# A change to a kernel

A Trainium2 kernel in raw Bass for eight cores. Each change is traced through the code before it is run; then its result is given, and at the end why.

## The inputs

From the reference program:

~~~python
kernel_name = 'mk_conv_seq_d4_conv_nchw512_r2_236206'
~~~

The reference program's inputs, by name, type and shape, before any split over the cores:

~~~text
x: float32 [8, 256, 32, 32]
L0_conv_gn_w: float32 [256]
L0_conv_gn_b: float32 [256]
L0_conv_wq: float32 [256, 256]
L0_conv_bq: float32 [256]
L0_conv_wk: float32 [256, 256]
L0_conv_bk: float32 [256]
L0_conv_wv: float32 [256, 256]
L0_conv_bv: float32 [256]
L0_conv_wp: float32 [256, 256]
L0_conv_bp: float32 [256]
L1_conv_gn_gamma: float32 [256]
L1_conv_gn_beta: float32 [256]
L1_conv_wq: float32 [256, 256]
L1_conv_bq: float32 [256]
L1_conv_wk: float32 [256, 256]
L1_conv_bk: float32 [256]
L1_conv_wv: float32 [256, 256]
L1_conv_bv: float32 [256]
L1_conv_wp: float32 [256, 256]
L1_conv_bp: float32 [256]
L2_conv_Wq: float32 [32, 256]
L2_conv_bq: float32 [32]
L2_conv_Wk: float32 [32, 256]
L2_conv_bk: float32 [32]
L2_conv_Wv: float32 [256, 256]
L2_conv_bv: float32 [256]
L2_conv_gamma: float32 [1]
L3_conv_w_proj: float32 [256, 768]
L3_conv_b_proj: float32 [768]
L3_conv_w_out: float32 [256, 256]
L3_conv_b_out: float32 [256]
~~~

## The kernel

This version passes the check below. Parts that the changes do not touch are left out, as marked.

~~~python
from contextlib import ExitStack
import concourse.bass as bass
from concourse import mybir
F32 = mybir.dt.float32
F32R = mybir.dt.float32r
ALU = mybir.AluOpType
ACT = mybir.ActivationFunctionType
AX_X = mybir.AxisListType.X
CORES = 8
P = 128
C = 256
CT = C // P
N = 1024
NT = N // P
CH = 512
NCH = N // CH
TCH = CH // P
GROUPS = 32
GN_EPS = 1e-6
D = 32
H = 8
HG = P // D
NG = H // HG
ST = 3 * D
SCALE_C = float(C) ** -0.5
SCALE_D = float(D) ** -0.5
DMA = 16
VW = C + 2
BLK = NG * NCH
STEPS3 = BLK * NT
RING3 = 3
PB3 = 5
PAIRS = HG * TCH
SINGLES = NCH * PAIRS
STEP_MAX = SINGLES // NT
LEAD = 4
MAX_FIRST = 4
PV_BANK, DEN_BANK, MAX_BANK = 3, 4, 5
MAX_BANKS = 3
# ... lines 40 to 47 stand in the diff
LAG = (2, 2, 3)
EARLY2 = {5: ((0, range(0, 3)),), 6: ((0, range(3, 6)),), 7: ((0, range(6, 8)), (1, range(0, 8)))}
SMALL = {}
for _l in range(2):
    for _name in ("gn_w", "gn_b", "bq", "bk", "bv", "bp"):
        SMALL[_l, _name] = (len(SMALL) * CT, CT)
_at = len(SMALL) * CT
for _key, _width in (((2, "bv"), CT), ((2, "gamma"), 1), ((2, "bq"), 1), ((2, "bk"), 1), ((3, "b"), 3 * NG), ((3, "b_out"), CT)):
# ... lines 56 to 58 left out
def build(nc, x, consts, small_dram, w_gn, w2, w3, out):
    ctx = ExitStack()
    with ctx:
# ... lines 62 to 67 left out
        banks = ctx.enter_context(nc.psum_tensor("banks", [P, 8, CH], F32))
        xa = sb("xa", [P, CT, N])
        h = sb("h", [P, CT, N])
        h_hi, h_lo = sb("h_hi", [P, CT, N], F32R), sb("h_lo", [P, CT, N], F32R)
# ... lines 72 to 93 left out
        w_qkv3 = [sb(f"w_qkv3_{s}", [P, 3, CT, C], F32R) for s in ("hi", "lo")]
# ... lines 95 to 97 left out
        ident, gmean = ident_mean[:, 0, :], ident_mean[:, 1, :]
        dev_mean = sb("dev_mean", [P, P])
# ... lines 100 to 103 left out
        t_b = sb("t_b", [P, 2])
        out_b = sb("out_b", [P, CT])
        def col(l, name):
            at, width = SMALL[l, name]
# ... lines 108 to 119 left out
        qk3 = [[(split_at[4 * g + 2 * part], split_at[4 * g + 2 * part + 1]) for part in range(2)] for g in range(NG)]
# ... lines 121 to 133 left out
        consts_loaded, small_loaded, x_loaded = sem("consts_loaded"), sem("small_loaded"), sems("x_loaded", CT)
        wqk_loaded, wvp_loaded, w2_loaded, w3_loaded, out_w_loaded = sems("wqk_loaded", 2), sems("wvp_loaded", 2), sem("w2_loaded"), sem("w3_loaded"), sem("out_w_loaded")
        ones_set, set_for_pool, bq_wide_set = sem("ones_set"), sem("set_for_pool"), sem("bq_wide_set")
        uw_made, vw_made, u_bias_made = (sems(n, 2) for n in ("uw_made", "vw_made", "u_bias_made"))
        uw_hi_done, uw_lo_done, vw_hi_done, vw_lo_done = (sems(n, 2) for n in ("uw_hi_done", "uw_lo_done", "vw_hi_done", "vw_lo_done"))
        u_bias_done, o_bias_made, o_bias_done = (sems(n, 2) for n in ("u_bias_done", "o_bias_made", "o_bias_done"))
        out_b_made, out_b_done = sem("out_b_made"), sem("out_b_done")
        gamma_done, ob2_done = sem("gamma_done"), sem("ob2_done")
        w2_hi, w2_lo, w3_hi, w3_lo = sem("w2_hi"), sem("w2_lo"), sem("w3_hi"), sem("w3_lo")
        chain = sem("chain")
        stats_made = sem("stats_made")
        dev_mean_set, bk_placed, t_bias_made = sem("dev_mean_set"), sem("bk_placed"), sem("t_bias_made")
# ... lines 146 to 149 left out
        hi_done, lo_done = sems("hi_done", 4), sems("lo_done", 4)
# ... lines 151 to 154 left out
        acc_made, x_new = sems("acc_made", 3), sems("x_new", 3)
        unit_made, unit_hi, unit_full, unit_lo = sem("unit_made"), sem("unit_hi"), sem("unit_full"), sem("unit_lo")
        stacked, pool_stacked, ones_placed = sems("stacked", len(STACKS)), sem("pool_stacked"), sem("ones_placed")
        first_made, first_done = sem("first_made"), sem("first_done")
        max3_made, max3_done, head_max_made, rows_made, rows_done = (sem(n) for n in ("max3_made", "max3_done", "head_max_made", "rows_made", "rows_done"))
        rows_placed = sems("rows_placed", BLK)
# ... lines 161 to 163 left out
        def tile(t):
            return slice(t * P, (t + 1) * P)
        def chunk(ch):
            return slice(ch * CH, (ch + 1) * CH)
        def pair(first):
            return banks[:, first:first + 2, :].rearrange("p a n -> p (a n)")
        def value_banks(j2):
            return 4 + 2 * (j2 % 2)
        def turned_half(part, it, half):
            return turned[:, it // TCH, part, half * TCH:(half + 1) * TCH, tile(it % TCH)]
        def turn_bank(half):
            return banks[:, 4 + half, :].rearrange("p (j n) -> p j n", n=P)
        def halves_turned(it, half):
            return NCH * it + half + 1
# ... lines 178 to 195 stand in the diff
            return probs3[PB3 - 1][:, k % HG, :]
        def stack_of(kind, g, ch):
            n = [k == kind and of == g and ch in chunks for k, of, chunks in STACKS].index(True)
            return stacked[n], 3 * DMA * (HG - POOL_HEADS if n == POOL_STACK else HG)
        def unit_index(kind, g, ch):
            return UNITS.index((kind, g, ch))
        RING = []
        for _s in range(STEPS3):
            if _s % NT == ROWS_AT + 1 and _s // NT + 1 < BLK:
                RING.append(("rows", _s // NT + 1, 0))
            RING += [("score", _s, hd) for hd in range(HG)]
        def ring(*use):
            n = RING.index(use)
            return n, banks[:, RING_BANK[n], :]
# ... lines 210 to 223 stand in the diff
            return banks[:, MAX_BANK + 1 + t, :]
        def rows_turned(n):
            return (ring3_full, ring("rows", n, 0)[0] + 1) if n else (rows_made, 1)
        def rows_copied(n):
            return (ring3_free, ring("rows", n, 0)[0] + 1) if n else (rows_done, 1)
        def sum_pairs(s):
            return range((s - SUM_AT) // 2, (s - SUM_AT) // 2 + 1) if s >= SUM_AT and s % 2 == 0 else range(0)
        def stack(eng, n, of_group, done):
            kind, g, chunks = STACKS[n]
            part = "qk".index(kind)
            lo_row, at = (2, 1)[part], slice(chunks[0] * CH, (chunks[-1] + 1) * CH)
            eng.wait_ge(unit_lo, qk_before(unit_index(kind, g, chunks[-1]) + 1))
            for hd in of_group:
                for r in range(3):
                    src = qk3[g][part][r == lo_row][D * hd:D * (hd + 1), at]
                    dst = stacks[g][part][D * r:D * (r + 1), chunks[0]:chunks[-1] + 1, hd, :]
                    src = src.rearrange("p (c n) -> p c n", n=CH)
                    eng.dma_start(dst.bitcast(F32), src.bitcast(F32)).then_inc(done, DMA)
        block = ctx.enter_context(nc.Block())
        @block.sync
        def _(sp):
            for t in range(CT):
                sp.dma_start(xa[:, t, :], x[:, t, :]).then_inc(x_loaded[t], DMA)
            for a in range(2):
                sp.dma_start(raw_qk[0][:, a, :, 0:C], w_gn[0][:, a]).then_inc(wqk_loaded[0], DMA)
            sp.dma_start(raw_vp[0], w_gn[0][:, 2:4]).then_inc(wvp_loaded[0], DMA)
            sp.wait_ge(x_loaded[CT - 1], DMA)
            sp.wait_ge(wqk_loaded[0], 2 * DMA)
            for a in range(2):
                sp.dma_start(raw_qk[1][:, a, :, 0:C], w_gn[1][:, a]).then_inc(wqk_loaded[1], DMA)
            sp.dma_start(raw_vp[1], w_gn[1][:, 2:4]).then_inc(wvp_loaded[1], DMA)
            sp.dma_start(raw2, w2).then_inc(w2_loaded, DMA)
            sp.dma_start(raw3, w3[:, 0:3]).then_inc(w3_loaded, DMA)
            sp.dma_start(out_w[:, :, :], w3[:, 3]).then_inc(out_w_loaded, DMA)
            def place_rows(n):
                sp.wait_ge(*rows_copied(n))
                dst = stacks[n // NCH][0][ST:ST + 1, n % NCH, :, :].rearrange("p h (t q) -> p (h t) q", q=P)
# ... lines 261 to 268 stand in the diff
                place_rows(n)
            for ch in range(NCH):
                for t in range(CT):
                    sp.wait_ge(out_done, CT * ch + t + 1)
                    sp.dma_start(out[:, t, chunk(ch)], xa[:, t, chunk(ch)]).then_inc(stored, DMA)
            sp.wait_ge(stored, DMA * NCH * CT)
        @block.tensor
        def _(pe):
            mm = nc.tensor.matmul
            def mm3(dst, lhs, rhs, first, last):
                for n, (i, j) in enumerate(((0, 0), (0, 1), (1, 0))):
                    ins = mm(dst, lhs[i], rhs[j], start=first and n == 0, stop=last and n == 2)
                return ins
            def halves(both, *at):
                return [b[at] for b in both]
            full = slice(0, P)
            h_both, u_both, v_both = (h_hi, h_lo), (u_hi, u_lo), (v_hi, v_lo)
            def make_u_weights(l):
                pe.wait_ge(wqk_loaded[l], 2 * DMA)
# ... lines 288 to 290 left out
                for t in range(CT):
                    for m in range(CT):
                        ins = mm(banks[:, UW_BANKS[t], 0:VW], wq[l][:, m, tile(t)], wk[l][:, m, :], start=m == 0, stop=m == CT - 1)
                    ins.then_inc(uw_made[l], 1)
            def make_v_weights(l, t):
                if t == 0:
                    pe.wait_ge(wvp_loaded[l], DMA)
                for m in range(CT):
                    ins = mm(banks[:, VW_BANK, t * C:(t + 1) * C], wv[l][:, m, tile(t)], wp[l][:, m, :], start=m == 0, stop=m == CT - 1)
                ins.then_inc(vw_made[l], 1)
            def make_u_bias(l):
                for t in range(CT):
                    for m in range(CT):
                        ins = mm(banks[:, BIAS_BANK, BIAS + t:BIAS + t + 1], wk[l][:, m, tile(t)], col(l, "bq")[:, m:m + 1], start=m == 0, stop=m == CT - 1)
                ins.then_inc(u_bias_made[l], 1)
            def make_t_biases():
                pe.wait_ge(bq_wide_set, 2)
                for l in range(2):
                    for m in range(CT):
                        ins = mm(banks[:, BIAS_BANK, T_BIAS + l:T_BIAS + l + 1], bq_wide[:, l, m, :], col(l, "bk")[:, m:m + 1], start=m == 0, stop=m == CT - 1)
                ins.then_inc(t_bias_made, 1)
            def make_o_bias(l):
                pe.wait_ge(v_lo_done[l], 4)
                for t in range(CT):
                    for m in range(CT):
                        ins = mm(banks[:, O_BIAS_BANK, t:t + 1], wp[l][:, m, tile(t)], col(l, "bv")[:, m:m + 1], start=m == 0, stop=m == CT - 1)
                ins.then_inc(o_bias_made[l], 1)
            def make_out_bias():
                pe.wait_ge(out_w_loaded, DMA)
                pe.wait_ge(v_lo_done[2], 1)
                for t in range(CT):
                    for g in range(NG):
                        ins = mm(banks[:, VW_BANK, t:t + 1], out_w[:, g, tile(t)], col(3, "b")[:, 2 * NG + g:2 * NG + g + 1], start=g == 0, stop=g == NG - 1)
                ins.then_inc(out_b_made, 1)
            def group_mean(l):
                pe.wait_ge(mv_made[l], CT)
                pe.wait_ge(dev_mean_set, 1)
                mm(banks[:, DMEAN_BANK, 0:CT], dev_mean[:, :], mv[:, :, 0], start=True, stop=True).then_inc(dmean_made, 1)
                mm(banks[:, GMEAN_BANK, 0:CT], gmean, mv[:, :, 0], start=True, stop=True).then_inc(gmean_made, 1)
                mm(banks[:, GVAR_BANK, 0:CT], gmean, mv[:, :, 1], start=True, stop=False)
            def group_variance(l):
                pe.wait_ge(gvar_in, l + 1)
                mm(banks[:, GVAR_BANK, 0:CT], gmean, vv[:, :], start=False, stop=True).then_inc(gvar_made, 1)
            def convolve_u(l, k):
# ... lines 335 to 338 left out
                if l < 2:
                    if k == 3:
                        pe.wait_ge(vw_lo_done[l], 1)
                    for t in range(CT):
                        pe.wait_ge(hi_done[l], CT * ch + t + 1)
                        for i in range(2):
                            mm(banks[:, k, :], u_w[i][:, t, tile(which)], h_hi[:, t, chunk(ch)], start=t == 0 and i == 0, stop=False)
                    for t in range(CT):
                        pe.wait_ge(lo_done[l], CT * ch + t + 1)
                        ins = mm(banks[:, k, :], u_w[0][:, t, tile(which)], h_lo[:, t, chunk(ch)], start=False, stop=t == CT - 1)
                else:
                    for t in range(CT):
                        pe.wait_ge(lo_done[l], CT * ch + t + 1)
                        ins = mm3(banks[0:ST, k, :], halves(qk_w2, full, which, t), halves(h_both, full, t, chunk(ch)), t == 0, t == CT - 1)
                ins.then_inc(u_made[l], 1)
            def convolve_u_first(l):
                parts = [(which, t) for t in range(CT) for which in range(2)]
                for which, t in parts:
                    pe.wait_ge(uw_hi_done[l], t + 1)
                    pe.wait_ge(hi_done[l], t + 1)
# ... lines 359 to 362 left out
                for which, t in parts:
                    pe.wait_ge(lo_done[l], t + 1)
# ... lines 365 to 367 left out
            def convolve_values(l, j2):
# ... lines 369 to 372 left out
                if j2 == 1 and l:
                    pe.wait_ge(x_new[l - 1], CT * NCH)
                if j2 == 1 and l < 2:
                    pe.wait_ge(u_bias_done[l], 1)
# ... lines 377 to 386 left out
            def scores(l, it):
# ... lines 388 to 391 left out
                for half in range(NCH):
                    dst = banks[:, 2 * (it % 2) + half, :]
# ... lines 394 to 399 left out
            def turn(l, it):
                pe.wait_ge(p_done[l], it + 1)
                for half in range(NCH):
                    if it == 0:
                        pe.wait_ge(v_lo_done[l], 3)
                    else:
                        pe.wait_ge(turned_lo[l], halves_turned(it - 1, half))
# ... lines 407 to 409 left out
            def weigh(l, ch, mt, keys, tiles=(0, TCH)):
                at = slice(tiles[0] * P, tiles[1] * P)
                if keys[0] == 0:
                    if ch == 0 and mt == 1 and l < 2:
                        pe.wait_ge(o_bias_done[l], 1)
                    if mt == 0:
                        pe.wait_ge(turned_lo[l], halves_turned(TCH * ch + tiles[1] - 1, NCH - 1))
                    if ch == 0:
                        pe.wait_ge(v_lo_done[l], NT // 2)
                    else:
                        pe.wait_ge(x_new[l], mt + 1)
                for jt in keys:
                    ins = mm3(banks[:, 6 + mt, at], halves(v_both, full, jt, tile(mt)), [turned[:, ch, part, jt, at] for part in range(2)],
                              jt == 0, jt == NT - 1)
                if keys[-1] == NT - 1 and tiles[1] == TCH:
                    ins.then_inc(acc_made[l], 1)
            def attend(l):
                all_keys, early, late = range(NT), range(NT // 2), range(NT // 2, NT)
                if l < 2:
                    convolve_u_first(l)
# ... lines 430 to 435 stand in the diff
                    convolve_values(l, 1)
                else:
                    for k in range(4):
                        convolve_u(l, k)
                    convolve_values(l, 0)
# ... lines 441 to 462 left out
                else:
                    turn(l, NT - 3)
                    weigh(l, 0, 0, early, (2, TCH))
                    turn(l, NT - 2)
                    weigh(l, 0, 0, late, (2, TCH))
                    turn(l, NT - 1)
                    weigh(l, 0, 1, all_keys, (2, TCH))
                if l < 2:
                    weigh(l, 1, 0, all_keys)
                    weigh(l, 1, 1, all_keys)
            def keep_busy(count):
                for _ in range(count):
# ... lines 475 to 485 stand in the diff
            make_u_bias(0)
            attend(0)
            make_u_weights(1)
            group_mean(1)
            group_variance(1)
            for t in range(CT):
                make_v_weights(1, t)
# ... lines 493 to 541 stand in the diff
            def turn_max3(n):
                pe.wait_ge(head_max_made, n + 1)
                if n:
                    pe.wait_ge(ring3_free, ring_before(ring("rows", n, 0)[0]))
                mm(row_bank(n), head_max[:, n, :], ident, start=True, stop=True).then_inc(rows_turned(n)[0], 1)
            def score3(s, hd):
                n = s // NT
# ... lines 549 to 556 stand in the diff
                            pe.wait_ge(*stack_of("k", 0, key_chunk))
                    pe.wait_ge(ones_placed, g + 1)
                    pe.wait_ge(rows_placed[n], DMA)
                use, dst = ring("score", s, hd)
                before = ring_before(use)
                if before:
                    pe.wait_ge(ring3_free, before)
                if use == four_from:
                    pe.wait_ge(max3_done, (BLK - 1) * SINGLES)
                mm(dst, stacks[g][1][0:ST + 1, jt // TCH, hd, tile(jt % TCH)], stacks[g][0][0:ST + 1, ch, hd, :], start=True, stop=True).then_inc(ring3_full, 1)
            def weigh3(s):
                n, jt = s // NT, s % NT
# ... lines 569 to 571 left out
                if jt == 0 and n:
                    pe.wait_ge(pv3_copied, n)
                for hd in range(HG):
                    ins = mm(banks[D * hd:D * (hd + 1), PV_BANK, :], v3[:, jt, (n // NCH * HG + hd) * D:(n // NCH * HG + hd + 1) * D],
                             probs3[s % PB3][:, hd, :], start=jt == 0, stop=jt == NT - 1)
                ins.then_inc(pv3_made, 1)
            def add_denominators(s, first, last):
                for hd in range(HG):
                    ins = mm(banks[D * hd:D * (hd + 1), DEN_BANK, :], ones[:, :], probs3[s % PB3][:, hd, :], start=first, stop=last)
                return ins
# ... lines 582 to 587 stand in the diff
                ins.then_inc(sum3_used, 1)
            def project(ch, t, groups):
                pe.wait_ge(heads_div, groups[-1] * NCH + ch + 1)
                if ch:
                    pe.wait_ge(out_done, t + 1)
                elif t == 0:
                    pe.wait_ge(max3_done, (BLK - 1) * SINGLES)
                for group in groups:
                    ins = mm(proj_bank(t), out_w[:, group, tile(t)], heads[:, group, chunk(ch)], start=group == 0, stop=group == NG - 1)
                if groups[-1] == NG - 1:
                    ins.then_inc(proj_made, 1)
# ... lines 599 to 617 stand in the diff
            for c in range(maxima_before(0)):
                row_max3(c)
            for s in range(STEPS3):
                n, jt = s // NT, s % NT
                maxima = list(maxima_by(s))
                for hd in range(HG):
                    score3(s, hd)
                    for c in maxima[hd:hd + 1]:
                        row_max3(c)
                for c in maxima[HG:]:
                    row_max3(c)
                if s:
                    weigh3(s - 1)
                for k in sum_pairs(s):
# ... lines 632 to 647 stand in the diff
        def _(act):
            run = nc.scalar.activation
            act.dma_start(small[:, :], small_dram).then_inc(small_loaded, DMA)
            act.dma_start(ident_mean[:, :, :], consts).then_inc(consts_loaded, DMA)
            def split_u_weights(l, tiles=range(CT)):
                for t in tiles:
# ... lines 654 to 663 left out
            def normalise(l, ch):
                for t in range(CT):
                    act.wait_ge(norm_made[l], t + 1)
                    run(h_hi[:, t, chunk(ch)], xa[:, t, chunk(ch)], ACT.Identity, bias=gn_t[:, t:t + 1], scale=gn_s[:, t:t + 1]).then_inc(hi_done[l], 1)
            def split_input(l, ch, tiles=range(CT)):
                for t in tiles:
                    act.wait_ge(x_new[l - 1], CT * ch + t + 1)
                    run(h_hi[:, t, chunk(ch)], xa[:, t, chunk(ch)], ACT.Copy).then_inc(hi_done[l], 1)
            def split_u(l, k):
                which, ch = k % 2, k // 2
                act.wait_ge(u_made[l], k + 1)
                if l < 2:
                    if k == 0:
                        act.wait_ge(u_bias_done[l], 1)
                    run(u_hi[:, which, chunk(ch)], banks[:, k, :], ACT.Identity, bias=u_b[:, l, which:which + 1]).then_inc(u_hi_done[l], 1)
                else:
                    run((q2, k2)[which][:, chunk(ch)], banks[0:ST, k, :], ACT.Identity, bias=col(2, ("bq", "bk")[which])[0:ST, :]).then_inc(u_hi_done[l], 1)
            def split_values(l, j2):
                act.wait_ge(v_made[l], j2 + 1)
                first = value_banks(j2)
                run(v_hi[:, 2 * j2:2 * j2 + 2, :], banks[:, first:first + 2, 0:C], ACT.Copy).then_inc(v_hi_done[l], 1)
            def exps(l, it):
                act.wait_ge(bias_set[l], it + 1)
                if it >= PB:
                    act.wait_ge(turn_made[l], halves_turned(it - PB, NCH - 1))
                run(probs[:, it % PB, :], pair(2 * (it % 2)), ACT.Exp, bias=bias[:, it:it + 1], scale=SCALE_C if l < 2 else 1.0,
                    accum_out=den[:, it:it + 1]).then_inc(exp_done[l], 1)
            def split_turned(l, it):
                for half in range(NCH):
                    act.wait_ge(turn_made[l], halves_turned(it, half))
                    run(turned_half(0, it, half), turn_bank(half), ACT.Copy).then_inc(turned_hi[l], 1)
# ... lines 695 to 747 left out
            def unit_high(n):
                kind, g, at = UNITS[n]
# ... lines 750 to 752 left out
                else:
                    part = "qk".index(kind)
                    run(qk3[g][part][0][:, chunk(at)], unit_bank(n), ACT.Identity, bias=col(3, "b")[:, part * NG + g:part * NG + g + 1]).then_inc(unit_hi, 1)
            def unit_entire(n):
                kind, g, at = UNITS[n]
# ... lines 758 to 762 left out
                run(unit_whole(k), unit_bank(n), ACT.Identity, bias=col(3, "b")[:, part * NG + g:part * NG + g + 1]).then_inc(unit_full, 1)
            def copy_rows(n):
                act.wait_ge(*rows_turned(n))
                if n >= 2:
                    act.wait_ge(rows_placed[n - 2], DMA)
                run(max_rows[n % 2], row_bank(n), ACT.Copy, scale=-1.0).then_inc(rows_copied(n)[0], 1)
            def exp3(s):
                if s == PB3 - 1:
                    act.wait_ge(unit_lo, qk_before(len(UNITS)))
                if s >= PB3:
                    before = s - PB3
                    act.wait_ge(pv3_made, before + 1)
                    if before % 2:
                        act.wait_ge(sum3_done, before // 2 + 1)
                    else:
                        act.wait_ge(sum3_used, before // 2 + 1)
                for hd in range(HG):
                    use, src = ring("score", s, hd)
                    act.wait_ge(ring3_full, use + 1)
                    run(probs3[s % PB3][:, hd, :], src, ACT.Exp, scale=SCALE_D).then_inc(ring3_free, 1)
# ... lines 783 to 799 left out
            for s in range(STEPS3):
                n, jt = s // NT, s % NT
                exp3(s)
                if jt == 0 and n:
                    copy_heads(n - 1)
                if jt == ROWS_AT and n + 1 < BLK:
                    copy_rows(n + 1)
        @block.gpsimd
        def _(pool):
            tt = nc.gpsimd.tensor_tensor
            pool.wait_ge(set_for_pool, 1)
# ... lines 811 to 821 stand in the diff
                    tt(rden[:, it:it + 1], den[:, it:it + 1], neg_one[:, :], ALU.pow).then_inc(rden_done[l], 1)
                    pool.wait_ge(rden_done[l], it + 1)
                    tt(probs[:, it % PB, :], probs[:, it % PB, :], rden[:, it:it + 1].to_broadcast([P, N]), ALU.mult).then_inc(p_done[l], 1)
            for l in range(3):
                if l < 2:
                    pool.wait_ge(ve_made, l + 1)
                    tt(rstd[:, :], ve[:, :], neg_half[:, :], ALU.pow).then_inc(rstd_made, 1)
                if l == 0:
                    pool.wait_ge(w2_loaded, DMA)
                    tt(gamma_wv, raw_v2, col(2, "gamma").to_broadcast([P, CT * C]), ALU.mult).then_inc(gamma_done, 1)
# ... lines 832 to 836 left out
            def unit_low(n):
                kind, g, at = UNITS[n]
# ... lines 839 to 841 left out
                pool.wait_ge(unit_full, qk_before(n) + 1)
                tt(lo[:, chunk(at)], unit_whole(qk_before(n)), hi[:, chunk(at)].bitcast(F32), ALU.subtract).then_inc(unit_lo, 1)
# ... lines 844 to 846 left out
            pool.wait_ge(hi_done[3], CT + 1)
            tt(h_lo[:, 0, chunk(1)], xa[:, 0, chunk(1)], h_hi[:, 0, chunk(1)].bitcast(F32), ALU.subtract).then_inc(lo_done[3], 1)
# ... lines 849 to 852 left out
            pool.wait_ge(unit_lo, qk_before(len(UNITS)))
            for g in range(1, NG):
                place_ones(g)
            def sum_pair(k):
# ... lines 857 to 859 left out
                tt(both, both, other, ALU.add).then_inc(sum3_done, 1)
            def divide_heads(n):
                pool.wait_ge(inverted, (DIVIDE_PARTS - 1) * (n + 1))
                pool.wait_ge(pv3_copied, n + 1)
                tt(heads[:, n // NCH, chunk(n % NCH)], heads_raw, rden3[:, :], ALU.mult).then_inc(heads_div, 1)
# ... lines 865 to 869 left out
        def _(dve):
            tt, ts, stt = nc.vector.tensor_tensor, nc.vector.tensor_scalar, nc.vector.scalar_tensor_tensor
# ... lines 872 to 881 left out
            def statistics(ch, tiles=range(CT)):
                for t in tiles:
                    nc.vector.bn_stats(stats[:, t, ch, :], xa[:, t, chunk(ch)]).then_inc(stats_made, 1)
            def normalise(l):
                dve.wait_ge(stats_made, (l + 1) * CT * NCH)
# ... lines 887 to 896 left out
                for t in range(CT):
                    stt(out=gn_t[:, t:t + 1], in0=gm[:, t:t + 1], scalar=gn_s[:, t:t + 1], in1=col(l, "gn_b")[:, t:t + 1],
                        op0=ALU.mult, op1=ALU.subtract, reverse1=True).then_inc(norm_made[l], 1)
                dve.wait_ge(norm_made[l], CT)
            def split_normalised(l, ch):
                for t in range(CT):
                    ts(h[:, t, chunk(ch)], xa[:, t, chunk(ch)], gn_s[:, t:t + 1], gn_t[:, t:t + 1], ALU.mult, ALU.add).then_inc(h_made[l], 1)
                if l == 0 and ch == 0:
                    split_u_weights(0)
                for t in range(CT):
                    part = ch * CT + t + 1
                    dve.wait_ge(h_made[l], part)
                    dve.wait_ge(hi_done[l], part)
                    tt(h_lo[:, t, chunk(ch)], h[:, t, chunk(ch)], h_hi[:, t, chunk(ch)].bitcast(F32), ALU.subtract).then_inc(lo_done[l], 1)
            def split_input(l, ch, tiles=range(CT)):
                for t in tiles:
                    dve.wait_ge(hi_done[l], ch * CT + t + 1)
                    tt(h_lo[:, t, chunk(ch)], xa[:, t, chunk(ch)], h_hi[:, t, chunk(ch)].bitcast(F32), ALU.subtract).then_inc(lo_done[l], 1)
            def split_u_weights(l):
                for t in range(CT):
# ... lines 917 to 931 stand in the diff
                tt(o_b[:, l, :], banks[:, O_BIAS_BANK, 0:CT], col(l, "bp"), ALU.add).then_inc(o_bias_done[l], 1)
            def keep_out_bias():
                dve.wait_ge(out_b_made, 1)
                tt(out_b[:, :], banks[:, VW_BANK, 0:CT], col(3, "b_out"), ALU.add).then_inc(out_b_done, 1)
            def split_u(l, k):
                which, ch = k % 2, k // 2
                dve.wait_ge(u_hi_done[l], k + 1)
                if l < 2:
                    stt(out=u_lo[:, which, chunk(ch)], in0=banks[:, k, :], scalar=u_b[:, l, which:which + 1],
                        in1=u_hi[:, which, chunk(ch)].bitcast(F32), op0=ALU.add, op1=ALU.subtract).then_inc(u_lo_done[l], 1)
                else:
                    rows = (slice(2 * D, 3 * D), slice(D, 2 * D))[which]
                    low = u_hi[rows, which, chunk(ch)]
                    stt(out=low, in0=banks[rows, k, :], scalar=col(2, ("bq", "bk")[which])[rows, :], in1=low.bitcast(F32),
                        op0=ALU.add, op1=ALU.subtract).then_inc(u_lo_done[l], 1)
            def split_values(l, j2):
                first = value_banks(j2)
                dve.wait_ge(v_hi_done[l], j2 + 1)
                if l < 2:
                    ts(t_row[:, 2 * j2:2 * j2 + 2].unsqueeze(2), banks[:, first:first + 2, C:C + 1], t_b[:, l:l + 1], None, ALU.add).then_inc(t_made[l], 1)
                tt(v_lo[:, 2 * j2:2 * j2 + 2, :], banks[:, first:first + 2, 0:C], v_hi[:, 2 * j2:2 * j2 + 2, :].bitcast(F32), ALU.subtract).then_inc(v_lo_done[l], 1)
            def row_maximum(l, it):
                at = slice(it, it + 1)
                dve.wait_ge(s_made[l], it + 1)
                if l == 2:
                    nc.vector.tensor_reduce(bias[:, at], pair(2 * (it % 2)), AX_X, ALU.max, negate=True).then_inc(bias_set[l], 1)
                else:
# ... lines 959 to 961 left out
                    stt(out=bias[:, at], in0=full_max[:, at], scalar=t_row[:, at], in1=neg_scale[:, :], op0=ALU.subtract, op1=ALU.mult).then_inc(bias_set[l], 1)
            def split_turned(l, it):
                for half in range(NCH):
                    dve.wait_ge(turned_hi[l], halves_turned(it, half))
                    tt(turned_half(1, it, half), turn_bank(half), turned_half(0, it, half).bitcast(F32), ALU.subtract).then_inc(turned_lo[l], 1)
            def finish(l, ch, mt):
                dve.wait_ge(acc_made[l], ch * CT + mt + 1)
                stt(out=xa[:, mt, chunk(ch)], in0=banks[:, 6 + mt, :], scalar=o_b[:, l, mt:mt + 1], in1=xa[:, mt, chunk(ch)],
                    op0=ALU.add, op1=ALU.add).then_inc(x_new[l], 1)
# ... lines 971 to 1009 left out
            for t in range(CT):
                dve.wait_ge(x_loaded[t], DMA)
                for ch in range(NCH):
                    statistics(ch, [t])
            dve.wait_ge(small_loaded, DMA)
# ... lines 1015 to 1019 left out
            dve.wait_ge(x_new[0], CT)
# ... lines 1021 to 1023 left out
            tt(qk_w2[1].rearrange("p a t c -> p (a t c)"), raw_qk2, qk_w2[0].rearrange("p a t c -> p (a t c)").bitcast(F32), ALU.subtract).then_inc(w2_lo, 1)
            dve.wait_ge(w2_hi, 2)
            tt(v_w2[1].rearrange("p t c -> p (t c)"), gamma_wv, v_w2[0].rearrange("p t c -> p (t c)").bitcast(F32), ALU.subtract).then_inc(w2_lo, 1)
            for t in range(CT):
                finish(0, 1, t)
                dve.wait_ge(x_new[0], CT + t + 1)
# ... lines 1030 to 1036 left out
            for part in range(3):
                dve.wait_ge(w3_hi, part + 1)
                tt(w_qkv3[1][:, part], raw3[:, part], w_qkv3[0][:, part].bitcast(F32), ALU.subtract).then_inc(w3_lo, 1)
# ... lines 1040 to 1045 left out
            def row_max3(c):
                n, m = 1 + c // SINGLES, c % SINGLES
                dve.wait_ge(max3_made, c + 1)
                nc.vector.tensor_reduce(half_max[:, n % 2, m // NCH, m % NCH:m % NCH + 1], max_bank(c), AX_X, ALU.max).then_inc(max3_done, 1)
                if m == SINGLES - 1:
                    dve.wait_ge(max3_done, c + 1)
                    join_halves(n)
            def join_halves(n):
                nc.vector.tensor_reduce(head_max[:, n, :], half_max[:, n % 2, :, :], AX_X, ALU.max).then_inc(head_max_made, 1)
            def first_maxima(half, t):
# ... lines 1056 to 1062 stand in the diff
                        dve.wait_ge(sum3_used, (n + 1) * (NT // 2))
                    else:
                        dve.wait_ge(den3_made, 1)
                    if n:
                        dve.wait_ge(heads_div, n)
                    nc.vector.transpose(rden3[:, :], banks[:, DEN_BANK, :]).then_inc(inverted, 1)
# ... lines 1069 to 1074 left out
            def divide_last():
                n = BLK - 1
                dve.wait_ge(inverted, (DIVIDE_PARTS - 1) * BLK)
                dve.wait_ge(pv3_made, STEPS3)
                tt(heads[:, n // NCH, chunk(n % NCH)], banks[:, PV_BANK, :], rden3[:, :], ALU.mult).then_inc(heads_div, 1)
            def add_projection(ch, t):
                dve.wait_ge(proj_made, ch * CT + t + 1)
                stt(out=xa[:, t, chunk(ch)], in0=proj_bank(t), scalar=out_b[:, t:t + 1], in1=xa[:, t, chunk(ch)],
                    op0=ALU.add, op1=ALU.add).then_inc(out_done, 1)
# ... lines 1084 to 1088 left out
            dve.wait_ge(lo_done[3], CT + 1)
            split_input(3, 1, [1])
            first_maxima(0, 3)
            for t in range(TCH):
                first_maxima(1, t)
            dve.wait_ge(first_done, 2 * NCH * TCH)
# ... lines 1095 to 1097 left out
            for s in range(STEPS3):
                n, jt = s // NT, s % NT
                maxima = list(maxima_by(s))
                for c in maxima[0:2]:
                    row_max3(c)
                if n and 0 <= jt - DIVIDE_AT < DIVIDE_PARTS - 1:
# ... lines 1104 to 1114 stand in the diff
    import numpy as np
    import concourse.bacc as bacc
    from concourse.bass_utils import run_bass_kernel_spmd
    inputs = {name: np.asarray(a) for name, a in inputs.items()}
    nc = bacc.Bacc("TRN2", target_bir_lowering=False, num_devices=1, dynamic_dma_scratch_size=1024)
    def tiles(w):
# ... lines 1121 to 1152 left out
~~~

## The check

Each version is built for the chip and then run in the instruction-level simulator with its race detector on. The run must end, and the outputs must be finite and agree with the reference within bounds. A version can fail by a data race, a semaphore race, a deadlock, NaN or inf, wrong values, a read of memory that it has not written, or a refusal by the build. The simulator fills memory that was never written with NaN and refuses most reads of bytes that still belong to an earlier tile. The race detector takes semaphore waits and drains, with what follows from them, as order. Queue order serves between TensorE's matmuls and transposes, except in the row-tile case below; on another engine it does not order a compute instruction's write after an earlier compute instruction's read, whatever the distance. It also counts as data races, when nothing orders them, two engines on one PSUM bank and 32-partition quadrant, reads included; two matmuls from different row tiles of one tiling mode into one bank and quadrant; and two Pool instructions in which different Q7 cores both read or both write the same 16 partitions, the cores being counted from each operand's start partition. A wait on an engine's compute instruction covers its earlier compute instructions. Most reads of SBUF or PSUM bytes last written under another tensor's name are refused, padding included.

## Change 1, to the kernel above

~~~diff
--- before.py
+++ after.py
@@ -40,8 +40,7 @@
 SUM_AT = 4
 DIVIDE_AT = 3
 DIVIDE_PARTS = 4
-ROWS_AT = 4
-PROJ_AT = 7
+ROWS_AT = 5
 STACKS = [("q", 0, (0,)), ("k", 0, (0,)), ("k", 0, (1,)), ("q", 0, (1,)), ("k", 1, (0, 1)), ("q", 1, (0, 1))]
 POOL_STACK = 3
 POOL_HEADS = 2
@@ -178,18 +177,20 @@
         UW_BANKS, VW_BANK = (5, 3), 4
         BIAS_BANK, BIAS, T_BIAS = 6, 8, 10
         DMEAN_BANK, GMEAN_BANK, GVAR_BANK = 1, 2, 7
-        FILLER_BANK, FILLERS = 3, (27, 5, 3)
+        FILLER_BANK, FILLERS = 3, (35, 3)
         O_BIAS_BANK = 7
-        UNITS = [("q", 0, 0), ("k", 0, 0), ("v", 0, 0), ("v", 0, 1), ("k", 0, 1), ("q", 0, 1),
-                 ("q", 1, 0), ("k", 1, 0), ("v", 0, 2), ("v", 0, 3), ("k", 1, 1), ("q", 1, 1)]
-        UNIT_BANKS = (0, 1, 6, 7)
+        UNITS = [("q", 0, 0), ("k", 0, 0), ("k", 0, 1), ("q", 0, 1), ("v", 0, 0), ("v", 0, 1),
+                 ("v", 0, 2), ("v", 0, 3), ("k", 1, 0), ("q", 1, 0), ("k", 1, 1), ("q", 1, 1)]
+        UNIT_BANKS = (0, 1, 0, 1, 0, 1, 0, 1, 0, 1, 7, 4)
         BESIDE = 2
-        LATE = 1
-        FIRST_BANK = 2
-        START3 = [("unit", 2), ("unit", 3), ("unit", 4), ("unit", 5), ("first", 0), ("unit", 6), ("first", 1), ("unit", 7), ("first", 2),
-                  ("unit", 8), ("first", 3), ("unit", 9), ("unit", 10)]
+        LATE = 3
+        FIRST_BANKS = (2, 4, 0, 2, 4, 0, 2, 4, 6, 2, 4, 6, 2, 4, 6, 2)
         def unit_bank(n):
-            return banks[:, UNIT_BANKS[n % len(UNIT_BANKS)], :]
+            return banks[:, UNIT_BANKS[n], :]
+        def unit_before(n):
+            return max((k for k in range(n) if UNIT_BANKS[k] == UNIT_BANKS[n]), default=None)
+        def first_pair(half, t, at):
+            return FIRST_BANKS[NCH * (half * TCH + t) + at // 2]
         def qk_before(n):
             return sum(kind != "v" for kind, _, _ in UNITS[:n])
         def unit_whole(k):
@@ -210,14 +211,16 @@
         def ring_before(use):
             return max((n + 1 for n in range(use) if RING_BANK[n] == RING_BANK[use]), default=0)
         def maxima_before(s):
-            return min(MAX_FIRST + (STEP_MAX + 2) * s, STEP_MAX * (s + LEAD), (BLK - 1) * SINGLES)
+            return min(MAX_FIRST + (STEP_MAX + 1) * s, STEP_MAX * (s + LEAD), (BLK - 1) * SINGLES)
         def maxima_by(s):
             return range(maxima_before(s), maxima_before(s + 1))
         WIDE_FROM = min(s for s in range(STEPS3) if maxima_before(s) == (BLK - 1) * SINGLES) + 1
         four_from = RING.index(("score", WIDE_FROM, 0))
         RING_BANK = [n % RING3 if n < four_from else (MAX_BANK, 0, 1, 2)[(n - four_from) % 4] for n in range(len(RING))]
+        def max_bank_number(c):
+            return MAX_BANK + c % MAX_BANKS
         def max_bank(c):
-            return banks[:, MAX_BANK + c % MAX_BANKS, :]
+            return banks[:, max_bank_number(c), :]
         def row_bank(n):
             return (ring("rows", n, 0)[1] if n else banks[:, PV_BANK, :])[0:PAIRS, 0:P]
         def proj_bank(t):
@@ -261,8 +264,8 @@
                 sp.dma_start(dst.bitcast(F32), max_rows[n % 2].bitcast(F32)).then_inc(rows_placed[n], DMA)
             for n in range(POOL_STACK):
                 stack(sp, n, range(HG), stacked[n])
+            place_rows(0)
             stack(sp, POOL_STACK, range(POOL_HEADS, HG), stacked[POOL_STACK])
-            place_rows(0)
             for n in range(POOL_STACK + 1, len(STACKS)):
                 stack(sp, n, range(HG), stacked[n])
             for n in range(1, BLK):
@@ -430,6 +433,7 @@
                     if l == 0:
                         for t in range(CT):
                             make_v_weights(0, t)
+                        make_t_biases()
                     for k in range(2, 4):
                         convolve_u(l, k)
                     convolve_values(l, 0)
@@ -475,11 +479,9 @@
                     mm(banks[:, FILLER_BANK, :], filler[:, 0:P], filler, start=True, stop=True)
             pe.wait_ge(filler_set, 1)
             keep_busy(FILLERS[0])
-            make_t_biases()
-            keep_busy(FILLERS[1])
             pe.wait_ge(consts_loaded, DMA)
             group_mean(0)
-            keep_busy(FILLERS[2])
+            keep_busy(FILLERS[1])
             group_variance(0)
             make_u_weights(0)
             pe.wait_ge(small_loaded, DMA)
@@ -493,49 +495,64 @@
             make_u_bias(1)
             attend(1)
             attend(2)
-            def convolve3(n):
+            def convolve3(n, tiles=range(CT)):
                 kind, g, at = UNITS[n]
                 dst = unit_bank(n)
-                pe.wait_ge(lo_done[3], CT * ((at if kind != "v" else at // 2) + 1))
-                if n == 0:
-                    pe.wait_ge(w3_lo, 3)
-                if BESIDE <= n < 2 * BESIDE:
-                    pe.wait_ge(x_new[2], CT + 1 + n - BESIDE)
-                if n >= 4:
-                    if UNITS[n - 4][0] == "v":
-                        pe.wait_ge(unit_hi, n - 3)
-                    else:
-                        pe.wait_ge(unit_full, qk_before(n - 3))
+                ch = at if kind != "v" else at // 2
+                if tiles[0] == 0:
+                    if n == 0:
+                        pe.wait_ge(w3_lo, 3)
+                    if n == BESIDE:
+                        pe.wait_ge(first_done, NCH * (TCH - 1))
+                    before = unit_before(n)
+                    if before is not None:
+                        if UNITS[before][0] == "v":
+                            pe.wait_ge(unit_hi, before + 1)
+                        else:
+                            pe.wait_ge(unit_full, qk_before(before + 1))
                 if kind == "v":
+                    pe.wait_ge(lo_done[3], CT * (ch + 1))
                     for e in range(2):
                         for t in range(CT):
                             ins = mm3(dst[:, e * C:(e + 1) * C], halves(h_both, full, t, tile(2 * at + e)), halves(w_qkv3, full, 2, t), t == 0, t == CT - 1)
                 else:
-                    for t in range(CT):
-                        ins = mm3(dst, halves(w_qkv3, full, "qk".index(kind), t, tile(g)), halves(h_both, full, t, chunk(at)), t == 0, t == CT - 1)
-                ins.then_inc(unit_made, 1)
+                    w_both = halves(w_qkv3, full, "qk".index(kind))
+                    for t in tiles:
+                        pe.wait_ge(hi_done[3], CT * ch + t + 1)
+                        for i in range(2):
+                            mm(dst, w_both[i][:, t, tile(g)], h_hi[:, t, chunk(at)], start=t == 0 and i == 0, stop=False)
+                        pe.wait_ge(lo_done[3], CT * ch + t + 1)
+                        ins = mm(dst, w_both[0][:, t, tile(g)], h_lo[:, t, chunk(at)], start=False, stop=t == CT - 1)
+                if tiles[-1] == CT - 1:
+                    ins.then_inc(unit_made, 1)
             def first_maxima(half, t):
                 pe.wait_ge(unit_hi, 1 + unit_index("k", 0, half))
-                if half or t:
-                    pe.wait_ge(first_done, NCH * (half * TCH + t))
+                group = half * TCH + t
+                if group:
+                    pe.wait_ge(first_done, NCH * group - 1)
+                if group == 1:
+                    pe.wait_ge(unit_full, BESIDE)
                 for hd in range(HG):
                     rows = slice(D * hd, D * (hd + 1))
-                    ins = mm(banks[:, FIRST_BANK + hd, :], qk3[0][0][0][rows, tile(t)], qk3[0][1][0][rows, chunk(half)], start=True, stop=True)
+                    ins = mm(banks[:, first_pair(half, t, hd) + hd % 2, :], qk3[0][0][0][rows, tile(t)], qk3[0][1][0][rows, chunk(half)], start=True, stop=True)
                     if hd % 2:
                         ins.then_inc(first_made, 1)
             def row_max3(c):
                 n, m = 1 + c // SINGLES, c % SINGLES
                 hd, t, half = m // (NCH * TCH), m // NCH % TCH, m % NCH
                 g, ch = n // NCH, n % NCH
+                by_pool = STACKS[POOL_STACK] == ("q", g, (ch,))
+                if m == (POOL_HEADS * NCH * TCH if by_pool else 0):
+                    pe.wait_ge(*stack_of("q", g, ch))
                 if m == 0:
-                    pe.wait_ge(*stack_of("q", g, ch))
-                    pe.wait_ge(pool_stacked, 3 * POOL_HEADS * DMA)
+                    if by_pool:
+                        pe.wait_ge(pool_stacked, 3 * POOL_HEADS * DMA)
                     for key_chunk in range(NCH):
                         pe.wait_ge(*stack_of("k", g, key_chunk))
                 if c == 0:
                     pe.wait_ge(first_done, 2 * NCH * TCH)
-                    pe.wait_ge(unit_hi, len(UNITS))
-                    pe.wait_ge(unit_full, qk_before(len(UNITS)))
+                if max_bank_number(c) == UNIT_BANKS[len(UNITS) - 2] and c < MAX_BANKS:
+                    pe.wait_ge(unit_full, qk_before(len(UNITS) - 1))
                 if c >= MAX_BANKS:
                     pe.wait_ge(max3_done, c - MAX_BANKS + 1)
                 mm(max_bank(c), stacks[g][0][0:ST, ch, hd, tile(t)], stacks[g][1][0:ST, half, hd, :], start=True, stop=True).then_inc(max3_made, 1)
@@ -549,8 +566,7 @@
                 g, ch, jt = n // NCH, n % NCH, s % NT
                 if jt == 0 and hd == 0:
                     if n == 0:
-                        pe.wait_ge(unit_full, qk_before(len(UNITS)))
-                        pe.wait_ge(unit_hi, len(UNITS))
+                        pe.wait_ge(unit_full, qk_before(len(UNITS) - 2))
                         pe.wait_ge(first_done, 2 * NCH * TCH)
                         pe.wait_ge(*stack_of("q", 0, 0))
                         for key_chunk in range(NCH):
@@ -582,6 +598,8 @@
             def denominators(k):
                 n, at = k // (NT // 2), k % (NT // 2)
                 pe.wait_ge(sum3_done, k + 1)
+                if k == 0:
+                    pe.wait_ge(unit_full, qk_before(len(UNITS)))
                 if at == 0 and n:
                     pe.wait_ge(inverted, (DIVIDE_PARTS - 1) * (n - 1) + 1)
                 ins = add_denominators(2 * k, at == 0, at == NT // 2 - 1)
@@ -599,19 +617,23 @@
             weigh(2, 1, 0, range(NT // 2))
             for n in range(BESIDE):
                 convolve3(n)
-            weigh(2, 1, 0, range(NT // 2, NT))
+            weigh(2, 1, 0, range(NT // 2, 6))
             first_maxima(0, 0)
+            weigh(2, 1, 0, range(6, NT))
+            first_maxima(0, 1)
             weigh(2, 1, 1, range(3))
-            first_maxima(0, 1)
-            weigh(2, 1, 1, range(3, 6))
             first_maxima(0, 2)
-            weigh(2, 1, 1, range(6, NT))
+            weigh(2, 1, 1, range(3, NT))
             first_maxima(0, 3)
-            for what, n in START3:
-                if what == "unit":
-                    convolve3(n)
-                else:
-                    first_maxima(1, n)
+            convolve3(2)
+            convolve3(3, range(1))
+            first_maxima(1, 0)
+            convolve3(3, range(1, CT))
+            for t in range(1, TCH):
+                convolve3(3 + t)
+                first_maxima(1, t)
+            for n in range(3 + TCH, len(UNITS) - LATE):
+                convolve3(n)
             turn_max3(0)
             for n in range(len(UNITS) - LATE, len(UNITS)):
                 convolve3(n)
@@ -632,16 +654,15 @@
                     denominators(k)
                 if jt == ROWS_AT and n + 1 < BLK:
                     turn_max3(n + 1)
-                if n == BLK - 1 and jt == PROJ_AT:
-                    for t in range(CT):
-                        project(0, t, range(NG))
-            for t in range(CT):
-                project(1, t, range(1))
+            project(0, 0, range(NG))
             denominators(STEPS3 // 2 - 2)
             add_denominators(STEPS3 - 2, False, False)
             pe.wait_ge(ring3_free, ring("score", STEPS3 - 1, HG - 1)[0] + 1)
             add_denominators(STEPS3 - 1, False, True).then_inc(den3_made, 1)
             weigh3(STEPS3 - 1)
+            project(0, 1, range(NG))
+            for t in range(CT):
+                project(1, t, range(1))
             for t in range(CT):
                 project(1, t, range(1, NG))
         @block.scalar
@@ -811,11 +832,11 @@
             pool.wait_ge(small_loaded, DMA)
             for l in range(2):
                 nc.gpsimd.tensor_copy(wk[l][:, :, C:VW], col(l, "bk").unsqueeze(2).to_broadcast([P, CT, VW - C])).then_inc(bk_placed, 1)
+            pool.wait_ge(consts_loaded, DMA)
+            tt(dev_mean[:, :], ident, gmean, ALU.subtract).then_inc(dev_mean_set, 1)
             for l in range(2):
                 tt(bq_wide[:, l, :, :], ones[:, 0:1].unsqueeze(2).to_broadcast([P, CT, P]), col(l, "bq").unsqueeze(2).to_broadcast([P, CT, P]),
                    ALU.mult).then_inc(bq_wide_set, 1)
-            pool.wait_ge(consts_loaded, DMA)
-            tt(dev_mean[:, :], ident, gmean, ALU.subtract).then_inc(dev_mean_set, 1)
             def attend(l):
                 for it in range(NT):
                     pool.wait_ge(exp_done[l], it + 1)
@@ -917,15 +938,15 @@
                     dve.wait_ge(uw_hi_done[l], t + 1)
                     tt(u_w[1][:, t, :], banks[:, UW_BANKS[t], 0:C], u_w[0][:, t, :].bitcast(F32), ALU.subtract).then_inc(uw_lo_done[l], 1)
             def split_v_weights(l):
+                if l == 0:
+                    dve.wait_ge(t_bias_made, 1)
+                    nc.vector.tensor_copy(t_b[:, :], banks[:, BIAS_BANK, T_BIAS:T_BIAS + 2])
                 dve.wait_ge(vw_hi_done[l], 1)
                 for t in range(CT):
                     tt(v_w[1][:, t, C:VW], banks[:, UW_BANKS[t], C:VW], v_w[0][:, t, C:VW].bitcast(F32), ALU.subtract)
                 tt(v_w[1][:, :, 0:C], banks[:, VW_BANK, :].rearrange("p (t c) -> p t c", t=CT), v_w[0][:, :, 0:C].bitcast(F32), ALU.subtract).then_inc(vw_lo_done[l], 1)
             def keep_u_bias(l):
                 dve.wait_ge(u_bias_made[l], 1)
-                if l == 0:
-                    dve.wait_ge(t_bias_made, 1)
-                    nc.vector.tensor_copy(t_b[:, :], banks[:, BIAS_BANK, T_BIAS:T_BIAS + 2])
                 nc.vector.tensor_copy(u_b[:, l, :], banks[:, BIAS_BANK, BIAS:BIAS + CT]).then_inc(u_bias_done[l], 1)
             def keep_o_bias(l):
                 dve.wait_ge(o_bias_made[l], 1)
@@ -1056,7 +1077,8 @@
                 of_heads = half_max[:, 0, :, half].rearrange("p (h t) -> p h t", h=HG)
                 for at in range(0, HG, 2):
                     dve.wait_ge(first_made, NCH * (half * TCH + t) + at // 2 + 1)
-                    nc.vector.tensor_reduce(of_heads[:, at:at + 2, t], banks[:, FIRST_BANK + at:FIRST_BANK + at + 2, :], AX_X, ALU.max).then_inc(first_done, 1)
+                    first = first_pair(half, t, at)
+                    nc.vector.tensor_reduce(of_heads[:, at:at + 2, t], banks[:, first:first + 2, :], AX_X, ALU.max).then_inc(first_done, 1)
             def invert_denominators(n, part):
                 if part == 0:
                     if n < BLK - 1:
@@ -1104,11 +1126,11 @@
                     invert_denominators(n - 1, jt - DIVIDE_AT)
                 for c in maxima[2:]:
                     row_max3(c)
-            for t in range(CT):
-                add_projection(0, t)
+            add_projection(0, 0)
             for part in range(DIVIDE_PARTS - 1):
                 invert_denominators(BLK - 1, part)
             divide_last()
+            add_projection(0, 1)
             for t in range(CT):
                 add_projection(1, t)
 def kernel(**inputs):
~~~

### Trace

1. Hunks in order.
 - Constants: `ROWS_AT` 4 to 5, `PROJ_AT` gone.
 - Banks: `FILLERS`, `UNITS` order, `UNIT_BANKS`, `LATE` 3, and `FIRST_BANKS` in place of `FIRST_BANK`/`START3`.
 - `maxima_before` slope 6 to 5; `max_bank_number` new.
 - SP: `place_rows(0)` ahead of stack 3.
 - PE: `make_t_biases` moved into `attend(0)`; `convolve3` gains `tiles` and per-tile waits; `first_maxima`, `row_max3`, `score3`, `denominators` get new waits; the start of layer 3 and the projections are reordered.
 - Pool: `dev_mean` before `bq_wide`.
 - DVE: the `t_b` copy moves to `split_v_weights`; first-maxima banks change; projections are reordered.

2. Constants. HG=4, TCH=4, NT=8, SINGLES=32, STEP_MAX=4, BLK=4, STEPS3=32. `maxima_before(s)` = min(4+5s, 4(s+4), 96): 4 at s=0, 34 at 6, 72 at 14, 96 at 20. Block n=1 needs 32 maxima before `turn_max3(1)` at the end of s=5, and 34 are issued. Block 2 at s=13 needs 64 and has 72. Block 3 at s=21 needs 96 and has 96. The ring puts "rows" at `ROWS_AT + 1`, before step 6's scores, matching PE and ACT order. WIDE_FROM is 21, and its first score waits `max3_done` 96. This closes.

3. First-maxima banks. Pairs p0..p15 start at 2,4,0,2,4,0,2,4,6,2,4,6,2,4,6,2, and each covers two banks. Group g waits `first_done` ≥ 2g-1, so pairs 0..2g-2 are read. Each reuse is three pairs back: p2g reuses 2g-3 and p2g+1 reuses 2g-2. Group 1 reuses p0 (wait 1), group 4's p9 reuses p6 (wait 7), and group 7's p15 reuses p12 (wait 13). These close. Row tiles of a pair go to different banks (`+ hd % 2`), and a later row tile in the same bank follows a DVE read, so there is no row-tile clash.

4. Could p2 in banks 0-1 meet units 0 and 1? `if group == 1: pe.wait_ge(unit_full, BESIDE)` waits 2, and `unit_hi` 2 is waited above it. Unit 2 in bank 0 waits `first_done` ≥ 6, so p5 (banks 0-1) is read. Half 1 never uses bank 0.

5. Could p8 (banks 6-7) meet `finish(2,1,*)`? The `x_new` wait was removed. Unit 2 is ("k",0,1) and waits `lo_done[3]` 4. That follows `hi_done` 4, which follows ACT's wait on `x_new[2]` 4. Both accumulator banks are read by then.

6. Unit trips. PE issues 0, 1, 2, 3 (tile 0), 3 (tile 1), 4, 5, 6, 7, 8, then the turn, then 9, 10, 11. The split unit 3 increments `unit_made` only in its second part. Between its parts only banks 6, 7, 2 and 3 are written, so bank 1's bits stay as they were. Units 4..9 wait for their bank's predecessor through `unit_before` (unit 8 waits `unit_hi` 7 for v unit 6). Units 10 (bank 7) and 11 (bank 4) have no predecessor unit. `turn_max3(0)` waits `head_max_made` 1, which follows DVE's wait on all 16 `first_done`. This closes.

7. Later users of those banks. `qk_before(10)` is 6, so `score3(0)` waits for units 8 and 9 to leave banks 0 and 1. v units 4..7 were evacuated before units 6..9 began, by the bank waits, so `v3` is covered too. c=2 is bank 7 and waits `unit_full` 7. `denominators(0)` in bank 4 waits 8. This relies on ACT doing high before entire; those loop lines are left out.

8. Could the new `unit_full` wait deadlock? Group 1 needs ACT's `unit_entire(0)` and `(1)` before `acc_made` 4, so ACT must not put them behind its split of chunk 1 tile 1. The ACT order stands in left-out lines, so no fault is shown. On DVE, group 2 needs `first_done` 3 before `acc_made` 4, where the old code already needed 4 there. Nothing tighter is printed for DVE.

9. `weigh(2,1,0)` in ranges 4..5 and 6..7: only the second ends at 7 and increments `acc_made`. `weigh(2,1,1)` is likewise in 0..2 and 3..7. Turn banks 4-5 are free before `first_maxima(0,0)`, because the first weigh waits `turned_lo` 16. Unit 0's earlier start on `hi_done` alone is safe for bank 0, since `turn` waited `p_done` 8, after the exps.

10. Stacks. For n=1 `by_pool` is true: m=0 waits `pool_stacked` for heads 0 and 1, and m=16 is hd=2, which waits SP's share. Other blocks wait at m=0. `place_rows(0)` earlier on SP needs `rows_done`; PE's path to the turn reads `qk3`, not the stacks, so there is no cycle. It writes row 96 of chunk 0, while stack 3 writes rows below 96 of chunk 1.

11. Projection. `project(0,0)` waits `heads_div` 3 and `max3_done` 96, then DVE adds it. PE then makes the denominators and `weigh3(31)`; DVE inverts, `divide_last`, and `add_projection(0,1)`. `project(1,1,range(1))` waits `out_done` 2, given by that add, whose `proj_made` 2 is issued before it. Final group 1 waits `heads_div` 4. Counts 1..4 of `proj_made` match. The order is acyclic.

12. T bias. `bq_wide_set` 2 still comes from Pool. The `t_b` copy precedes `vw_lo_done[0]` on DVE, and `convolve_u` k=3 waits that, so the values' write to bank 6 and the later read of `t_b` are ordered. Does `keep_u_bias(0)` reading bank 6 columns 8-9 now overlap PE's write of columns 10-11? It used to wait `t_bias_made`. The Trainium skill says the PSUM bank is what collides, not the address. PE before `make_t_biases` waits `lo_done[0]` 2 from DVE, which covers the copy if DVE issues `keep_u_bias(0)` before that split. Its call is in left-out lines. This stays open as a possible bank race, not shown.

13. Forecast: every printed bank handover closes. The riskiest new access that can be closed is p8 in banks 6-7, closed by unit 2's `pe.wait_ge(lo_done[3], CT * ch + t + 1)`. Two doubts hang on unseen order: `keep_u_bias(0)` against `make_t_biases` (a race), then ACT's `unit_entire` (a deadlock). With no fault shown, a pass is forecast.

Verdict before the run: it passes the check (chance of passing: 62 in 100).

### Result

The version failed with a data race.

~~~text
PsumBankConflict: PSUM bank conflict (core 0): PE WRITE(banks) and the earlier DVE READ(banks) both use PSUM bank 6, partitions 0-31, and nothing orders them: the earlier instruction is DVE instruction #23 and engine PE is only synchronized with DVE instructions through #22.
Prior Instruction I-3224 : DVE TensorCopy wait:S[u_bias_made0]>=1 out=[dt.float32@u_b_set:[[4, 128], [1, 2]]] in=[dt.float32@banks_set+3080:[[4096, 128], [1, 2]]]  update:S[u_bias_done0]++1
Current Instruction I-248 :  PE Matmult wait:S[bq_wide_set]>=2 out=[dt.float32@banks_set+3082:[[4096, 128], [1, 1]]] in=[dt.float32@small_set+6:[[37, 128], [1, 1]], dt.float32@bq_wide_set:[[512, 128], [1, 128]]] start_tensor_calc=True stop_tensor_calc=False tile_size=(128, 128) tile_position=(0, 0) 
~~~

## Trying a fix

Step 12 found this. The message's DVE #23, the `u_b` copy of `keep_u_bias(0)`, reads bank 6 while PE's first `make_t_biases` matmul writes it. PE is synchronized only through #22, so the `lo_done[0]` wait that the step relied on does not cover the copy.

~~~diff
--- before.py
+++ after.py
@@ -309,4 +309,5 @@
             def make_t_biases():
                 pe.wait_ge(bq_wide_set, 2)
+                pe.wait_ge(u_bias_done[0], 1)
                 for l in range(2):
                     for m in range(CT):
~~~

The count of `u_bias_done[0]` comes from the reported copy, so the wait orders the bank 6 write after it. DVE #23 directly follows work that PE already waited for and needs only `u_bias_made[0]`, issued before `attend(0)`. The `t_bias_made` wait in `split_v_weights` must therefore come later, so no cycle closes. The remaining risk is a later hidden fault in layer 3, where ACT's order of `unit_entire` and several bank handovers rest on left-out lines. Chance of passing: 73 in 100.

The patched version passed the check.

The pass confirms that the added wait orders the write after the reported read and closes no cycle in the simulator; the patched version was not run on a chip. The patch cures the fault. It keeps every move that the change made. The feared fault in layer 3 did not appear, though no run tested those hunks alone.

## Why change 1 failed

The rule that decides the case stands in the stated check and in the Trainium skill's PSUM page: two engines conflict on one bank and 32-partition quadrant, reads included, so disjoint columns do not help.

Before the change, PE issued `make_t_biases()` ahead of `make_u_bias(0)`. The wait on `u_bias_made[0]` therefore covered both writes before DVE read, and `dve.wait_ge(t_bias_made, 1)` said so again.

On a chip, the same skill page reports a hardware collision error, and mostly wrong data for the colliding reader, when the two accesses overlap in time. Whether they would overlap here was not run.

The trace in hindsight. Step 12 reached the right pair and the right bank rule, then left it "open as a possible bank race, not shown", and step 13 forecast a pass. Step 13's "every printed bank handover closes" was false: bank 6 goes from the read in `keep_u_bias(0)` to the write in `make_t_biases()`, and no printed wait closes that.

The printed code gave a strong reason for suspicion. The diff puts the PE writes after `make_u_bias(0)`, so the order needed is now read before write, and it adds no wait on `u_bias_done[0]`. In the printed PE code, `u_bias_done` is waited for only in `convolve_values` at `j2 == 1`, which comes after `make_t_biases()`. Safety therefore rested on where the left-out lines place the copy relative to the `lo_done[0]` split.

Step 13 named the unit-order doubt second, and step 8 had rightly said that no fault is shown there. The patched version keeps those waits and passed, so that deadlock did not occur in the simulator. Step 1 left out that a wait is removed from `keep_u_bias`. Step 12 recalls that wait, and for the reversed order offers only the `lo_done[0]` wait, on a condition that it could not check. The message shows that the condition fails: PE is synchronized through DVE #22, and the copy is #23.

To carry over. When a matmul is moved past another engine's read of the same PSUM bank, the old order is reversed: look for a chain of waits, new or already there, that puts the write after that read. Disjoint columns do not help. Where such a chain would rest on lines that are not printed, the order is open and should not be counted as closed.
